# Output projection computed token-major straight into PSUM, with the attention copy and its transposes removed and the residual sum moved earlier

A Trainium2 kernel in raw Bass, reviewed for correctness before it was run.

## The reference

~~~python
import numpy as np
import jax
import jax.numpy as jnp
def _softmax(x, axis=-1):
    return jax.nn.softmax(x, axis=axis)
def _gelu(x):
    return jax.nn.gelu(x, approximate=True)
def _silu(x):
    return jax.nn.silu(x)
def _sigmoid(x):
    return jax.nn.sigmoid(x)
def _layernorm(x, axis=-1, eps=1e-05):
    m = jnp.mean(x, axis=axis, keepdims=True)
    v = jnp.var(x, axis=axis, keepdims=True)
    return (x - m) / jnp.sqrt(v + eps)
def _scatter_add(tgt, idx, src, axis=0):
    return tgt.at[idx].add(src)
def _segment_sum(src, seg, n):
    return jax.ops.segment_sum(src, seg, n)
kernel_name = 'mk_seq_postln_d1_jaxref_r4_38a46f'
def setup_inputs(seed: int=0):
    np.random.seed(seed)
    _w = jnp.asarray
    def _L0_attn_setup():
        import jax, jax.numpy as jnp
        import numpy as np
        H, KV, D = (8, 2, 64)
        RD = D // 4
        ROPE_THETA = 10000.0
        def _rope_cos_sin(seq_len, dtype):
            inv_freq = 1.0 / ROPE_THETA ** (jnp.arange(0, RD, 2, dtype=jnp.float32) / RD)
            pos = jnp.arange(seq_len, dtype=jnp.float32)
            freqs = pos[:, None] * inv_freq[None, :]
            emb = jnp.concatenate([freqs, freqs], axis=-1)
            return (jnp.cos(emb).astype(dtype), jnp.sin(emb).astype(dtype))
        def _apply_partial_rope(x, cos, sin):
            x_rot, x_pass = (x[..., :RD], x[..., RD:])
            half = RD // 2
            rot = jnp.concatenate([-x_rot[..., half:], x_rot[..., :half]], axis=-1)
            x_rot = x_rot * cos[None, None] + rot * sin[None, None]
            return jnp.concatenate([x_rot, x_pass], axis=-1)
        key = jax.random.key(seed)
        ks = jax.random.split(key, 5)
        B, S, hid = (4, 512, 256)
        s = 0.02
        return {'hidden_states': jax.random.normal(ks[0], (B, S, hid), jnp.float32), 'Wq': jax.random.normal(ks[1], (hid, H * D * 2), jnp.float32) * s, 'Wk': jax.random.normal(ks[2], (hid, KV * D), jnp.float32) * s, 'Wv': jax.random.normal(ks[3], (hid, KV * D), jnp.float32) * s, 'Wo': jax.random.normal(ks[4], (H * D, hid), jnp.float32) * s}
    _L0_attn_in = _L0_attn_setup()
    def _L0_ffn_setup():
        import jax, jax.numpy as jnp
        import numpy as np
        def _bitlinear(x, w_latent):
            scale = jax.lax.stop_gradient(jnp.clip(jnp.mean(jnp.abs(w_latent), axis=1, keepdims=True), 1e-05, None))
            tern = jnp.clip(jnp.round(w_latent / scale), -1.0, 1.0)
            w = w_latent + jax.lax.stop_gradient(tern - w_latent)
            return x @ (w * scale).T
        key = jax.random.key(seed)
        ks = jax.random.split(key, 6)
        dim, hidden, rank = (256, 1024, 16)
        B, S = (4, 1024)
        x = jax.random.normal(ks[0], (B, S, dim), dtype=jnp.float32)
        w_fc = 0.02 * jax.random.normal(ks[1], (hidden, dim), dtype=jnp.float32)
        w_proj = 0.02 * jax.random.normal(ks[2], (dim, hidden), dtype=jnp.float32)
        u = 0.02 * jax.random.normal(ks[3], (hidden, rank), dtype=jnp.float32)
        v = 0.02 * jax.random.normal(ks[4], (rank, dim), dtype=jnp.float32)
        fast_b = jax.random.normal(ks[5], (rank, rank), dtype=jnp.float32)
        gate = jnp.float32(0.05)
        return {'x': x, 'fast_b': fast_b, 'w_fc': w_fc, 'w_proj': w_proj, 'u': u, 'v': v, 'gate': gate}
    _L0_ffn_in = _L0_ffn_setup()
    _d = {'L0_attn_hidden_states': _L0_attn_in['hidden_states'], 'L0_attn_Wq': _L0_attn_in['Wq'], 'L0_attn_Wk': _L0_attn_in['Wk'], 'L0_attn_Wv': _L0_attn_in['Wv'], 'L0_attn_Wo': _L0_attn_in['Wo'], 'L0_ffn_fast_b': _L0_ffn_in['fast_b'], 'L0_ffn_w_fc': _L0_ffn_in['w_fc'], 'L0_ffn_w_proj': _L0_ffn_in['w_proj'], 'L0_ffn_u': _L0_ffn_in['u'], 'L0_ffn_v': _L0_ffn_in['v'], 'L0_ffn_gate': _L0_ffn_in['gate']}
    _x0 = _d['L0_attn_hidden_states']
    _d['L0_attn_hidden_states'] = jax.random.normal(jax.random.fold_in(jax.random.key(seed), 1), (2, 2048, 256), dtype=_x0.dtype)
    del _x0
    return _d
def reference(L0_attn_hidden_states, L0_attn_Wq, L0_attn_Wk, L0_attn_Wv, L0_attn_Wo, L0_ffn_fast_b, L0_ffn_w_fc, L0_ffn_w_proj, L0_ffn_u, L0_ffn_v, L0_ffn_gate):
    def _L0_attn_ref(hidden_states, Wq, Wk, Wv, Wo):
        import jax, jax.numpy as jnp
        import numpy as np
        H, KV, D = (8, 2, 64)
        RD = D // 4
        ROPE_THETA = 10000.0
        def _rope_cos_sin(seq_len, dtype):
            inv_freq = 1.0 / ROPE_THETA ** (jnp.arange(0, RD, 2, dtype=jnp.float32) / RD)
            pos = jnp.arange(seq_len, dtype=jnp.float32)
            freqs = pos[:, None] * inv_freq[None, :]
            emb = jnp.concatenate([freqs, freqs], axis=-1)
            return (jnp.cos(emb).astype(dtype), jnp.sin(emb).astype(dtype))
        def _apply_partial_rope(x, cos, sin):
            x_rot, x_pass = (x[..., :RD], x[..., RD:])
            half = RD // 2
            rot = jnp.concatenate([-x_rot[..., half:], x_rot[..., :half]], axis=-1)
            x_rot = x_rot * cos[None, None] + rot * sin[None, None]
            return jnp.concatenate([x_rot, x_pass], axis=-1)
        B, S, _ = hidden_states.shape
        G = H // KV
        qg = hidden_states @ Wq
        q, gate = (qg[..., :H * D], qg[..., H * D:])
        k = hidden_states @ Wk
        v = hidden_states @ Wv
        q = q.reshape(B, S, H, D).transpose(0, 2, 1, 3)
        k = k.reshape(B, S, KV, D).transpose(0, 2, 1, 3)
        v = v.reshape(B, S, KV, D).transpose(0, 2, 1, 3)
        cos, sin = _rope_cos_sin(S, q.dtype)
        q = _apply_partial_rope(q, cos, sin)
        k = _apply_partial_rope(k, cos, sin)
        qg4 = q.reshape(B, KV, G, S, D)
        scores = jnp.einsum('bkgsd,bktd->bkgst', qg4, k) / jnp.sqrt(jnp.asarray(D, q.dtype))
        attn = jax.nn.softmax(scores, axis=-1)
        out = jnp.einsum('bkgst,bktd->bkgsd', attn, v)
        out = out.reshape(B, H, S, D).transpose(0, 2, 1, 3).reshape(B, S, H * D)
        out = out * jax.nn.silu(gate)
        return out @ Wo
    def _L0_ffn_ref(x, fast_b, w_fc, w_proj, u, v, gate):
        import jax, jax.numpy as jnp
        import numpy as np
        def _bitlinear(x, w_latent):
            scale = jax.lax.stop_gradient(jnp.clip(jnp.mean(jnp.abs(w_latent), axis=1, keepdims=True), 1e-05, None))
            tern = jnp.clip(jnp.round(w_latent / scale), -1.0, 1.0)
            w = w_latent + jax.lax.stop_gradient(tern - w_latent)
            return x @ (w * scale).T
        h = _bitlinear(x, w_fc) + gate * (x @ v.T @ fast_b.T @ u.T)
        r = jnp.maximum(h, 0.0)
        return _bitlinear(r * r, w_proj)
    x = L0_attn_hidden_states
    x = _layernorm(x + _L0_attn_ref(x, L0_attn_Wq, L0_attn_Wk, L0_attn_Wv, L0_attn_Wo), axis=-1)
    x = _layernorm(x + _L0_ffn_ref(x, L0_ffn_fast_b, L0_ffn_w_fc, L0_ffn_w_proj, L0_ffn_u, L0_ffn_v, L0_ffn_gate), axis=-1)
    return x
_drawn_inputs = setup_inputs
def setup_inputs(seed=0):
    import zlib
    import numpy as np
    out = dict(_drawn_inputs(seed))
    spreads = {}
    factors = {'L0_attn_Wq': 8.0,
     'L0_attn_Wk': 8.0,
     'L0_attn_Wv': 8.0,
     'L0_attn_Wo': 8.0,
     'L0_ffn_fast_b': 8.0,
     'L0_ffn_u': 8.0,
     'L0_ffn_v': 8.0}
    for name, (base, spread) in spreads.items():
        noise = np.random.default_rng([zlib.crc32(name.encode()), seed]).standard_normal(out[name].shape)
        drawn = base * np.exp(spread * noise) if base else spread * noise
        out[name] = jnp.asarray(drawn.astype(out[name].dtype))
    for name, factor in factors.items():
        out[name] = (out[name] * factor).astype(out[name].dtype)
    return out
~~~

## The kernel before

This version passed the check below.

Parts that the change does not touch are left out, as marked.

~~~python
from contextlib import ExitStack
import numpy as np
import concourse.bass as bass
from concourse import mybir
F32 = mybir.dt.float32
F32R = mybir.dt.float32r
ALU = mybir.AluOpType
ACT = mybir.ActivationFunctionType
AX_X = mybir.AxisListType.X
P = 128
BATCH, SEQ, HID = 2, 2048, 256
HEADS, KVH, D = 8, 2, 64
ROT = D // 4
FFN, RANK = 1024, 16
EPS = 1e-5
CHUNK = 512
NCH = SEQ // CHUNK
PAIRS = HEADS // 2
UNITS = NCH * PAIRS
STEPS = SEQ // P
HC = HID // P
KEYCH = SEQ // CHUNK
TILES = CHUNK // P
PASSES = TILES * KEYCH
JT = FFN // P
STAGES = NCH + UNITS
RING = 4
SLOTS = 4
LEAD = 6
HEAD = 12
RECIP_STEPS = (4, 5, 8, 10)
PARTS = len(RECIP_STEPS)
AHEAD = 3
PRIME = 4
# ... lines 35 to 48 left out
def layer_kernel(nc, x, xT, wq, wk, wv, wo, fast_bT, w_fc, w_proj, uT, v_lr, gate, tables, ident_in, out):
    ctx = ExitStack()
    with ctx:
        def sb(name, shape, dt=F32):
            return ctx.enter_context(nc.sbuf_tensor(name, shape, dt))
        def ps(name, shape):
            return ctx.enter_context(nc.psum_tensor(name, shape, F32))
        def sem(name):
            return ctx.enter_context(nc.semaphore(name))
# ... lines 58 to 79 left out
        low_sb = sb("low_sb", [P, 2, CHUNK], F32R)
        probs = sb("probs", [P, RING, 2 * CHUNK])
        acc = sb("acc", [P, 2, 2 * CHUNK])
        maxp = sb("maxp", [P, 2, 2 * PASSES])
# ... lines 84 to 88 left out
        mv = sb("mv", [P, TILES, 2])
        var_eps = sb("var_eps", [P, TILES])
        std = sb("std", [P, TILES])
        rstd = sb("rstd", [P, TILES])
        scales = sb("scales", [P, 3, JT + HC])
        probs_halves = probs[:, :, :].rearrange("p r (h n) -> p r h n", h=2)
        acc_halves = acc[:, :, :].rearrange("p r (h n) -> p r h n", h=2)
        table = [tables_sb[:, i, :, :] for i in range(2)] + [probs_halves[:, i, :, :] for i in range(2)]
        raw = [raw_sb[:, i, :] for i in range(2)] + [probs_halves[:, 2, i, :] for i in range(2)]
        rot = [rot_sb[:, i, :] for i in range(2)] + [probs_halves[:, 3, i, :] for i in range(2)]
        high = [high_sb[:, i, :] for i in range(2)] + [acc_halves[:, i, 0, :].bitcast(F32R) for i in range(2)]
        low = [low_sb[:, i, :] for i in range(2)] + [acc_halves[:, i, 1, :].bitcast(F32R) for i in range(2)]
        attnT = probs[:, 0, :].rearrange("p (h n) -> p h n", h=HC)
        y1 = probs[:, 1, :].rearrange("p (i c) -> p i c", c=HID)
        x1s = [probs[:, 2 + i, :].rearrange("p (i c) -> p i c", c=HID) for i in range(2)]
        x1_high = low_sb[:, :, :]
        x1_low = high_sb[:, :, :]
        w_high, w_low = [ka[:, i, :].rearrange("p (h n) -> p h n", h=HC) for i in range(2)]
        y2 = oge[:, 0:2, :].rearrange("p a (b c) -> p (a b) c", c=HID)
        xres = acc[:, 0, :].rearrange("p (i c) -> p i c", c=HID)
        yout = acc[:, 1, :].rearrange("p (i c) -> p i c", c=HID)
        relu_ring = [raw[0], raw[1]] + [v_sb[:, i * TILES:(i + 1) * TILES, :].rearrange("p i n -> p (i n)")
                                        for i in range(2)]
        sq_high = qa[:, :, :, :].rearrange("p a h n -> p (a h) n")
        sq_low = qb[:, :, :, :].rearrange("p a h n -> p (a h) n")
        wfc_nat = og[:, 0:4, :].rearrange("p a (b c) -> p (a b) c", c=HID)
        wfc_w = og[:, 4:8, :].rearrange("p a (b c) -> p (a b) c", c=HID)
        wp_nat = og[:, 8:12, :].rearrange("p (a b) c -> p a (b c)", a=HC)
        wp_w = og[:, 12:16, :].rearrange("p (a b) c -> p a (b c)", a=HC)
        spare = oge[:, :, :].rearrange("p a n -> p (a n)")
        uT_sb = spare[0:RANK, 0:FFN]
        v_lr_sb = spare[0:RANK, FFN:FFN + HID]
        bv_sb = spare[0:RANK, FFN + HID:FFN + 2 * HID]
        fbT_sb = maxp[0:RANK, 0, 0:RANK]
# ... lines 123 to 139 left out
        m_placed = sem("m_placed")
        xres_loaded = sem("xres_loaded")
        y_stored = sem("y_stored")
        q_ready = sem("q_ready")
        v_ready = sem("v_ready")
        max_ready = sem("max_ready")
        mt_ready = sem("mt_ready")
        scores_ready = sem("scores_ready")
        pv_done = sem("pv_done")
        den_ready = sem("den_ready")
        gate_ready = sem("gate_ready")
        attn_ready = sem("attn_ready")
        tr_ready = sem("tr_ready")
        x1t_ready = sem("x1t_ready")
        ffn1_ready = sem("ffn1_ready")
        ffn2_ready = sem("ffn2_ready")
        w_rounded = sem("w_rounded")
        w_split = sem("w_split")
        x1t_split = sem("x1t_split")
        PE_SEMS = [q_ready, v_ready, max_ready, mt_ready, scores_ready, pv_done, den_ready, gate_ready,
                   attn_ready, tr_ready, x1t_ready, ffn1_ready, ffn2_ready]
        q_copied = sem("q_copied")
        v_copied = sem("v_copied")
        rounded = [sem(f"rounded{i}") for i in range(SLOTS)]
        probs_ready = sem("probs_ready")
        gate_copied = sem("gate_copied")
        o_copied = sem("o_copied")
        attn_copied = sem("attn_copied")
        x1t_copied = sem("x1t_copied")
        relu_done = sem("relu_done")
        std_done = sem("std_done")
        sq_rounded = sem("sq_rounded")
        ACT_SEMS = [q_copied, v_copied, *rounded, probs_ready, gate_copied, o_copied, attn_copied,
                    x1t_copied, relu_done, sq_rounded, std_done, w_rounded]
        maxed = sem("maxed")
        max8_done = sem("max8_done")
        m_copied = sem("m_copied")
        sum_b = sem("sum_b")
        den_used = sem("den_used")
        recip_done = sem("recip_done")
        ln_chain = sem("ln_chain")
        res_done = sem("res_done")
        y2_done = sem("y2_done")
        y2_summed = sem("y2_summed")
        sq_split = sem("sq_split")
# ... lines 185 to 187 left out
        DVE_SEMS = [maxed, max8_done, m_copied, sum_b, den_used, recip_done, ln_chain, res_done, sq_split, y2_summed,
                    y2_done, var_ready, x1_done, post_done, x1t_split]
        sum_a = sem("sum_a")
        og_step = sem("og_step")
# ... lines 192 to 194 left out
        POOL_SEMS = [w_split, sum_a, og_step, squared, *rope_step, *low_done]
# ... lines 196 to 198 left out
        FRONT = [("q", 0, 0, "dve"), ("k", 0, 1, "dve"), ("k", 1, 2, "pool"), ("k", 2, 3, "pool"),
                 ("k", 3, 0, "pool"), ("q", 1, 1, "pool"), ("q", 2, 0, "pool")]
        PRO = len(FRONT)
# ... lines 202 to 223 left out
        def rope_low(eng, stage, b):
            slot, i = stage[0], uses(stage, b)
            eng.wait_ge(rounded[slot], done(i + 1))
            eng.wait_ge(placed[slot], placed_before(stage, b))
            eng.tensor_tensor(low[slot], raw[slot], high[slot].bitcast(F32), ALU.subtract).then_inc(low_done[slot], 1)
        def add_exponentials(eng, ops, b, c, k, hd, summed, after=None):
# ... lines 230 to 235 left out
            if t == 1:
                eng.wait_ge(probs_ready, done(n + 1))
                eng.wait_ge(den_ready, done(b * UNITS + c * PAIRS + p - 1))
                ops.tensor_tensor(total, probs[:, (k - 1) % RING, cols], part, ALU.add).then_inc(summed, 2)
            elif t > 1:
                eng.wait_ge(probs_ready, done(n + 1))
                eng.wait_ge(summed, done(n))
                ops.tensor_tensor(total, total, part, ALU.add).then_inc(summed, 1)
        FRONT_BANKS = [misc, ob]
        MAX_PAIRS = [mx[:, :, :], sc[:, 2:4, :]]
        ROTARY_ROWS = slice(0, P, 4)
        block = ctx.enter_context(nc.Block())
        @block.sync
        def _(sp):
# ... lines 250 to 270 left out
            def swap_rows(stage, number, b):
                slot = stage[0]
                sp.wait_ge(q_copied, done(b * STAGES + number + 1))
                for to, frm in ((0, 4), (4, 0)):
                    sp.dma_start(rot[slot][to::8], raw[slot][frm::8]).then_inc(rot_placed[slot], 16)
# ... lines 276 to 306 left out
            with sp.Fori(0, BATCH) as b:
# ... lines 308 to 337 left out
                attention_steps(sp, step(b))
                def load_residual(c):
                    n = b * NCH + c
                    if c == 0:
                        sp.wait_ge(og_step, done(2 * UNITS * (b + 1)))
                    sp.wait_ge(res_done, done(n * TILES))
                    sp.dma_start(xres, x_tiles[:, n, :, :]).then_inc(xres_loaded, 16)
                load_residual(0)
                with sp.If(b < BATCH - 1):
                    sp.wait_ge(gate_ready, done((b + 1) * UNITS))
                    sp.dma_start(xT_sb[:, :, :], xT_v[:, :, SEQ:2 * SEQ]).then_inc(xT_loaded, 16)
                    for slot in range(2):
                        sp.dma_start(table[slot][ROTARY_ROWS], tables[ROTARY_ROWS, 0, :, :])\
                          .then_inc(tables_loaded[slot], 16)
                load_residual(1)
                for c in range(NCH):
                    n = b * NCH + c
                    sp.wait_ge(post_done, done(n + 1))
                    sp.dma_start(out_tiles[:, n, :, :], yout).then_inc(y_stored, 16)
                    if c + 2 < NCH:
                        load_residual(c + 2)
            sp.wait_ge(y_stored, 16 * (BATCH * NCH + 1))
        @block.tensor
        def _(pe):
            for s in PE_SEMS:
                pe.sem_inc(s, PRIME)
            pe.wait_ge(ffn_loaded, 16 * 6)
            nc.tensor.matmul(misc[0:RANK, 0:HID], fbT_sb, v_lr_sb, start=True, stop=True).then_inc(setup_pe, 1)
            pe.wait_ge(setup_act, 1)
            for j in range(JT):
                mm = nc.tensor.matmul(sc[:, j // 2, (j % 2) * HID:(j % 2 + 1) * HID],
                                      uT_sb[:, j * P:(j + 1) * P], bv_sb, start=True, stop=True)
            mm.then_inc(setup_pe, 1)
            pe.wait_ge(setup_dve, 1)
            banks = [mx[:, 0, :], mx[:, 1, :], ob[:, :], misc[:, :]]
            for h in range(HC):
                for j in range(JT):
                    tr = nc.tensor.transpose(banks[2 * h + j // 4][:, (j % 4) * P:(j % 4 + 1) * P],
                                             wfc_w[:, j, h * P:(h + 1) * P], ident[:, :])
            tr.then_inc(setup_pe, 1)
            pe.wait_ge(setup_dve, 2)
            for j in range(JT):
# ... lines 380 to 384 left out
            for i in range(2):
                mm = nc.tensor.matmul(misc[i * D:(i + 1) * D, 0:HID], ones[:, :], wp_scale[:, :],
                                      start=True, stop=True)
            mm.then_inc(setup_pe, 1)
            pe.wait_ge(setup_act, 3)
            def project(w, col, chunk, semaphore, bank=misc):
                for h in range(HC):
                    mm = nc.tensor.matmul(bank[:, :], w[:, h, col:col + P],
                                          xT_sb[:, h, bass.ds(chunk * CHUNK, CHUNK)],
                                          start=(h == 0), stop=(h == HC - 1))
                mm.then_inc(semaphore, 1)
            def v_group(g, b):
                if g >= 2:
                    pe.wait_ge(v_copied, done(b * TILES + g - 1))
                for i in range(TILES):
                    tile = g * TILES + i
                    for h in range(HC):
                        mm = nc.tensor.matmul(sc[:, g % 2, i * P:(i + 1) * P], xT_sb[:, h, tile * P:(tile + 1) * P],
                                              wv_sb[:, h, :], start=(h == 0), stop=(h == HC - 1))
                mm.then_inc(v_ready, 1)
            def pass_of_two_heads(banks, pair, j):
                queries = slice(j % TILES * P, (j % TILES + 1) * P)
# ... lines 407 to 418 left out
            def max_transpose(b, c, p):
                pe.wait_ge(max8_done, done(b * UNITS + c * PAIRS + p + 1))
                nc.tensor.transpose(misc[0:2 * TILES, 0:P], max8[:, :], ident[:, :]).then_inc(mt_ready, 1)
            def scores(b, c, k):
                p, t = k // STEPS, k % STEPS
                n = (b * UNITS + c * PAIRS) * STEPS + k
                keys, kv = slice(t * P, (t + 1) * P), p % PAIRS // 2
                if t == 0:
                    pe.wait_ge(m_placed, 16 * (b * UNITS + c * PAIRS + p + 2))
                pe.wait_ge(probs_ready, done(n - 1))
                for hd in range(2):
                    nc.tensor.matmul(sc[:, 2 * (k % 2) + hd, :], ka[:, kv, keys], qa[:, p % PAIRS, hd, :],
                                     start=True, stop=False)
                for hd in range(2):
                    mm = nc.tensor.matmul(sc[:, 2 * (k % 2) + hd, :], kb[:, kv, keys],
                                          qb[:, p % PAIRS, hd, :], start=False, stop=True)
                mm.then_inc(scores_ready, 1)
            def weighted_v(b, c, k):
                p, t = k // STEPS, k % STEPS
                n = (b * UNITS + c * PAIRS) * STEPS + k
                kv = p % PAIRS // 2
                pe.wait_ge(probs_ready, done(n + 1))
                if t == 0:
                    pe.wait_ge(o_copied, done(b * UNITS + c * PAIRS + p))
                for hd in range(2):
                    mm = nc.tensor.matmul(ob[hd * D:(hd + 1) * D, :], v_sb[:, t, kv * D:(kv + 1) * D],
                                          probs[:, k % RING, hd * CHUNK:(hd + 1) * CHUNK],
                                          start=(t == 0), stop=(t == STEPS - 1))
                mm.then_inc(pv_done, 1)
            def denominators(b, c, p):
                unit = b * UNITS + c * PAIRS + p
                pe.wait_ge(sum_a, done((unit + 1) * STEPS))
                pe.wait_ge(sum_b, done((unit + 1) * STEPS))
                for hd in range(2):
                    mm = nc.tensor.matmul(misc[hd * D:(hd + 1) * D, :], ones[:, :],
                                          acc[:, p % 2, hd * CHUNK:(hd + 1) * CHUNK], start=True, stop=True)
                mm.then_inc(den_ready, 1)
            def step(b):
                def emit(c, k):
# ... lines 458 to 472 left out
                    if t == 1 and not first(c, p):
                        pe.wait_ge(gate_copied, done(unit))
                        denominators(b, c, p - 1)
                    if t == 5 and has_q(c, p):
# ... lines 477 to 481 left out
                    if t == 11 and exists(c, p, 1):
                        if has_q(c, p):
                            pe.wait_ge(q_copied, done(b * STAGES + c * PAIRS + PRO + p + 1))
                        else:
                            pe.wait_ge(den_used, done(unit))
                        max_transpose(b, c, p + 1)
                    if t == 13:
                        if exists(c, p, 1):
                            pe.wait_ge(m_copied, done(unit + 2))
                        else:
                            pe.wait_ge(den_used, done(unit))
                        project(wqg_sb, HEADS * D + p % PAIRS * P, c, gate_ready)
                return emit
            def output_projection(n, c):
                pe.wait_ge(attn_copied, done(n * HC))
                if c >= 2:
                    pe.wait_ge(x1t_split, done((n - 1) * HC))
                for h in range(HC):
                    for p in range(PAIRS):
                        mm = nc.tensor.matmul(sc[:, h, :], wo_sb[:, p, h * P:(h + 1) * P],
                                              og[:, c * PAIRS + p, :], start=(p == 0), stop=(p == PAIRS - 1))
                    mm.then_inc(attn_ready, 1)
            def output_transposes(n):
                pe.wait_ge(attn_copied, done((n + 1) * HC))
                pe.wait_ge(res_done, done(n * TILES))
                for i in range(TILES):
                    for h in range(HC):
                        tr = nc.tensor.transpose(sc[:, 2 + i // 2, (i % 2) * HID + h * P:(i % 2) * HID + (h + 1) * P],
                                                 attnT[:, h, i * P:(i + 1) * P], ident[:, :])
                    if i % 2:
                        tr.then_inc(tr_ready, 1)
            def x1_transposes(n, x1, attention_copies):
                pe.wait_ge(x1_done, done((n + 1) * TILES))
                pe.wait_ge(attn_copied, done(attention_copies))
                for h in range(HC):
                    for i in range(TILES):
                        tr = nc.tensor.transpose(sc[:, h, i * P:(i + 1) * P], x1[:, i, h * P:(h + 1) * P], ident[:, :])
                    tr.then_inc(x1t_ready, 1)
            def ffn_up(n):
                for j in range(JT):
                    if j >= 2:
                        pe.wait_ge(relu_done, done(n * JT + j - 1))
                    else:
                        pe.wait_ge(relu_done, done(n * JT))
                    for w, x1t in ((w_high, x1_high), (w_low, x1_high), (w_high, x1_low)):
                        for h in range(HC):
                            if j == 0 and w is w_high:
                                pe.wait_ge(x1t_copied if x1t is x1_high else x1t_split, done(n * HC + h + 1))
                            mm = nc.tensor.matmul(mx[:, j % 2, :], w[:, h, j * P:(j + 1) * P], x1t[:, h, :],
                                                  start=(w is w_high and x1t is x1_high and h == 0),
                                                  stop=(x1t is x1_low and h == HC - 1))
                    mm.then_inc(ffn1_ready, 1)
            def ffn_down(n, hidden_tiles):
                for j in hidden_tiles:
# ... lines 536 to 538 left out
                    for i in range(TILES):
# ... lines 540 to 544 left out
                        if j == JT - 1 and i % 2:
                            mm.then_inc(ffn2_ready, 1)
            with pe.Fori(0, BATCH) as b:
                pe.wait_ge(xT_loaded, 16 * (b + 1))
                pe.wait_ge(y2_done, done(b * NCH * TILES))
                pe.wait_ge(weights_loaded, 16 * 4)
                def front_project(s):
                    what, n = FRONT[s][0:2]
                    if s >= 2:
                        pe.wait_ge(q_copied, done(b * STAGES + s - 1))
                    if what == "k":
                        project(wk_sb, 0, n, q_ready, FRONT_BANKS[s % 2])
# ... lines 557 to 581 left out
                for i in range(2):
                    front_pair(1, i)
                pe.wait_ge(q_copied, done(b * STAGES + PRO))
                max_transpose(b, 0, 0)
                for i in range(2, LEAD):
                    front_pair(1, i)
                pe.wait_ge(v_copied, done((b + 1) * TILES))
                scores(b, 0, 0)
                pe.wait_ge(maxed, done((b * UNITS + 1) * PASSES + LEAD))
                attention_steps(pe, step(b))
                pe.wait_ge(gate_copied, done((b + 1) * UNITS))
                denominators(b, NCH - 1, PAIRS - 1)
                first_n = b * NCH
                output_projection(first_n, 0)
                output_transposes(first_n)
                output_projection(first_n + 1, 1)
                x1_transposes(first_n, x1s[0], (first_n + 2) * HC)
                pe.wait_ge(w_split, done(4 * (b + 1)))
                for c in range(NCH):
                    ffn_up(first_n + c)
                    if c + 1 < NCH:
                        output_transposes(first_n + c + 1)
                    if c + 2 < NCH:
                        if c + 2 == NCH - 1:
                            pe.wait_ge(og_step, done(2 * UNITS * (b + 1)))
                        output_projection(first_n + c + 2, c + 2)
                    ffn_down(first_n + c, range(JT - 2))
                    if c + 1 < NCH:
                        x1_transposes(first_n + c + 1, x1s[(c + 1) % 2], (first_n + min(c + 3, NCH)) * HC)
                    ffn_down(first_n + c, range(JT - 2, JT))
        @block.scalar
        def _(act):
            for s in ACT_SEMS:
                act.sem_inc(s, PRIME)
            act.wait_ge(setup_pe, 1)
            nc.scalar.activation(bv_sb, misc[0:RANK, 0:HID], ACT.Copy, scale=gate_sb[0:RANK, 0:1]).then_inc(setup_act, 1)
            act.wait_ge(setup_pe, 3)
            for h in range(HC):
                for q, bank in enumerate(([mx[:, 0, :], mx[:, 1, :]], [ob[:, :], misc[:, :]])[h]):
                    last = nc.scalar.copy(wfcT[:, h, q * CHUNK:(q + 1) * CHUNK], bank)
            last.then_inc(setup_act, 1)
            act.wait_ge(setup_pe, 4)
            for q in range(4):
                nc.scalar.copy(wpT[:, 2 * q:2 * q + 2, :], sc[:, q, :].rearrange("p (a c) -> p a c", a=2))
            last = nc.scalar.copy(wp_scale[:, :], misc[:, 0:HID])
            last.then_inc(setup_act, 1)
            def copy_stage(stage, number, b, in_front=False):
# ... lines 629 to 633 left out
                bank = FRONT_BANKS[number % 2] if in_front else misc
                nc.scalar.copy(raw[slot], bank[:, :]).then_inc(q_copied, 1)
            def round_stage(stage, b):
                slot = stage[0]
# ... lines 638 to 640 left out
                act.wait_ge(placed[slot], placed_before(stage, b))
                nc.scalar.copy(high[slot], raw[slot]).then_inc(rounded[slot], 1)
            def copy_v(g, b):
                act.wait_ge(v_ready, done(b * TILES + g + 1))
                nc.scalar.copy(v_sb[:, g * TILES:(g + 1) * TILES, :],
                               sc[:, g % 2, :].rearrange("p (a c) -> p a c", a=TILES)).then_inc(v_copied, 1)
            def copy_o(b, c, p):
                unit = b * UNITS + c * PAIRS + p
                act.wait_ge(pv_done, done((unit + 1) * STEPS))
                act.wait_ge(og_step, done(2 * unit))
                nc.scalar.copy(o_sb, ob[:, :]).then_inc(o_copied, 1)
            def step(b):
                def emit(c, k):
# ... lines 654 to 659 left out
                    act.wait_ge(sum_b, done(n + 1 - RING))
                    nc.scalar.activation(probs[:, k % RING, :].rearrange("p (h n) -> p h n", h=2),
                                         sc[:, 2 * (k % 2):2 * (k % 2) + 2, :], ACT.Exp,
                                         scale=float(D) ** -0.5).then_inc(probs_ready, 1)
                    if t == 0 and not first(c, p):
                        copy_o(b, c, p - 1)
                    if t == 6 and has_q(c, p):
                        copy_stage(behind(p, c), PRO + c * PAIRS + p, b)
                    if t == 14:
                        act.wait_ge(gate_ready, done(unit + 1))
                        act.wait_ge(og_step, done(2 * unit))
                        nc.scalar.activation(e_sb, misc[:, :], ACT.Exp, scale=-1.0)
                        nc.scalar.copy(g_sb, misc[:, :]).then_inc(gate_copied, 1)
                    if t == 11 and has_q(c, p):
                        round_stage(behind(p, c), b)
                return emit
            def copy_attention(n):
                act.wait_ge(tr_ready, done(2 * n))
                for h in range(HC):
                    act.wait_ge(attn_ready, done(n * HC + h + 1))
                    nc.scalar.copy(attnT[:, h, :], sc[:, h, :]).then_inc(attn_copied, 1)
            def deviation(count):
                act.wait_ge(var_ready, done(count + 1))
                nc.scalar.activation(std[:, :], var_eps[:, :], ACT.Sqrt).then_inc(std_done, 1)
            def copy_x1(n):
                act.wait_ge(ffn1_ready, done(n * JT))
                for h in range(HC):
                    act.wait_ge(x1t_ready, done(n * HC + h + 1))
                    nc.scalar.copy(x1_high[:, h, :], sc[:, h, :]).then_inc(x1t_copied, 1)
            def relu(n, j):
                act.wait_ge(sq_split, done(n * JT + j + 1 - len(relu_ring)))
                act.wait_ge(ffn1_ready, done(n * JT + j + 1))
                nc.scalar.activation(relu_ring[j % 4], mx[:, j % 2, :], ACT.Relu).then_inc(relu_done, 1)
            def round_square(n, j):
                if j == 0:
                    act.wait_ge(ffn2_ready, done(2 * n))
                act.wait_ge(squared, done(n * JT + j + 1))
                nc.scalar.copy(sq_high[:, j, :], relu_ring[j % 4]).then_inc(sq_rounded, 1)
            with act.Fori(0, BATCH) as b:
                act.wait_ge(y2_summed, done(b * NCH))
# ... lines 700 to 712 left out
                front_round(3)
                front_round(4)
                copy_v(2, b)
                front_copy(6)
                copy_v(3, b)
                front_round(5)
                front_round(6)
                attention_steps(act, step(b))
                copy_o(b, NCH - 1, PAIRS - 1)
                for q in range(4):
                    h, cols = q // 2, slice(q % 2 * CHUNK, (q % 2 + 1) * CHUNK)
                    nc.scalar.copy(w_high[:, h, cols], wfcT[:, h, cols]).then_inc(w_rounded, 1)
                copy_attention(b * NCH)
                deviation(2 * b * NCH)
                copy_attention(b * NCH + 1)
                for c in range(NCH):
                    n = b * NCH + c
                    copy_x1(n)
                    for j in range(JT + 1):
                        if j < JT:
                            relu(n, j)
                        if j >= 1:
                            round_square(n, j - 1)
                        if j == JT // 2 and c >= 1:
                            deviation(2 * n)
                    if c + 1 < NCH:
                        deviation(2 * n + 1)
                    if c + 2 < NCH:
                        copy_attention(n + 2)
                deviation(2 * (b + 1) * NCH - 1)
        @block.gpsimd
        def _(pool):
            for s in POOL_SEMS:
                pool.sem_inc(s, PRIME)
            def gated(b, c, p):
                unit = b * UNITS + c * PAIRS + p
                pool.wait_ge(recip_done, done(PARTS * (unit + 1)))
                nc.gpsimd.tensor_tensor(e_sb, e_sb, g_sb, ALU.mult).then_inc(og_step, 1)
                pool.wait_ge(og_step, done(2 * unit + 1))
                pool.wait_ge(o_copied, done(unit + 1))
                nc.gpsimd.tensor_tensor(og[:, c * PAIRS + p, :], o_sb, e_sb, ALU.mult)\
                  .then_inc(og_step, 1)
            def step(b):
# ... lines 756 to 789 left out
        def _(dve):
# ... lines 791 to 802 left out
            full, half, neg = scales[:, 0, :], scales[:, 1, :], scales[:, 2, :]
            def thresholds(cols, w, count):
                link(nc.vector.tensor_reduce(full[:, cols], w, AX_X, ALU.add, apply_absolute_value=True))
                link(nc.vector.tensor_scalar(full[:, cols], full[:, cols], 1.0 / count, 1e-5, ALU.mult, ALU.max))
# ... lines 807 to 858 left out
            def fold_denominator(b, c, p):
                unit = b * UNITS + c * PAIRS + p
                dve.wait_ge(den_ready, done(unit + 1))
                dve.wait_ge(gate_copied, done(unit + 1))
                nc.vector.scalar_tensor_tensor(out=e_sb, in0=e_sb, scalar=1.0, in1=misc[:, :],
                                               op0=ALU.add, op1=ALU.mult).then_inc(den_used, 1)
# ... lines 865 to 887 left out
            LN_LINKS = 2 * TILES + 2
            setup_links = chain[0]
            def variances(count, src):
                base = setup_links + count * LN_LINKS
                end = TILES - 1
# ... lines 893 to 900 left out
                dve.wait_ge(ln_chain, done(base + 2 * TILES + 1))
                nc.vector.tensor_scalar_add(var_eps[:, end:TILES], mv[:, end:TILES, 1], EPS).then_inc(var_ready, 1)
            def normalise(count, src, dst, signal):
                dve.wait_ge(std_done, done(count + 1))
                nc.vector.reciprocal(rstd[:, :], std[:, :]).then_inc(ln_chain, 1)
                dve.wait_ge(ln_chain, done(setup_links + (count + 1) * LN_LINKS))
                for i in range(TILES):
                    last = nc.vector.tensor_scalar(dst[:, i, :], src[:, i, :], mv[:, i, 0:1], rstd[:, i:i + 1],
                                                   ALU.subtract, ALU.mult)
                    if signal is not None:
                        last.then_inc(signal, 1)
                return last
            def first_norm(n, c, count):
                dve.wait_ge(xres_loaded, 16 * (n + 1))
                for i in range(TILES):
                    if i % 2 == 0:
                        dve.wait_ge(tr_ready, done(2 * n + i // 2 + 1))
                    nc.vector.tensor_tensor(y1[:, i, :], sc[:, 2 + i // 2, (i % 2) * HID:(i % 2 + 1) * HID],
                                            xres[:, i, :], ALU.add).then_inc(res_done, 1)
                dve.wait_ge(res_done, done((n + 1) * TILES))
                variances(count, y1)
                normalise(count, y1, x1s[c % 2], x1_done)
            def second_sum(n, c, count):
                for i in range(TILES):
                    if i % 2 == 0:
                        dve.wait_ge(ffn2_ready, done(2 * n + i // 2 + 1))
                    bank = (ob if i < 2 else misc)[:, (i % 2) * HID:(i % 2 + 1) * HID]
                    nc.vector.tensor_tensor(y2[:, i, :], bank, wp_scale[:, :], ALU.mult).then_inc(y2_done, 1)
                for i in range(TILES):
                    dve.wait_ge(y2_done, done(n * TILES + i + 1))
                    last = nc.vector.tensor_tensor(y2[:, i, :], y2[:, i, :], x1s[c % 2][:, i, :], ALU.add)
                last.then_inc(y2_summed, 1)
                dve.wait_ge(y2_summed, done(n + 1))
                variances(count, y2)
            def second_norm(n, count):
                dve.wait_ge(y_stored, 16 * (n + 1))
                normalise(count, y2, yout, None).then_inc(post_done, 1)
            def split_x1(n):
                dve.wait_ge(ffn1_ready, done(n * JT))
                for h in range(HC):
                    dve.wait_ge(x1t_copied, done(n * HC + h + 1))
                    nc.vector.tensor_tensor(x1_low[:, h, :], sc[:, h, :], x1_high[:, h, :].bitcast(F32),
                                            ALU.subtract).then_inc(x1t_split, 1)
            def split_square(n, j):
                dve.wait_ge(sq_rounded, done(n * JT + j + 1))
                nc.vector.tensor_tensor(sq_low[:, j, :], relu_ring[j % 4], sq_high[:, j, :].bitcast(F32),
                                        ALU.subtract).then_inc(sq_split, 1)
            with dve.Fori(0, BATCH) as b:
                nc.vector.memset(probs[:, 3, :], 0.0).then_inc(rot_cleared, 1)
                def front_reduce(p, i):
                    if i == 0:
# ... lines 952 to 961 left out
                for i in range(PASSES):
                    front_reduce(0, i)
                final_max(b, 0, 0)
                for i in range(LEAD):
                    front_reduce(1, i)
                    if i == 0:
                        copy_max(b, 0, 0)
                attention_steps(dve, step(b))
                fold_denominator(b, NCH - 1, PAIRS - 1)
                for q in range(PARTS):
                    reciprocal(b, NCH - 1, PAIRS - 1, q)
                count = 2 * NCH * b
                first_norm(b * NCH, 0, count)
                for c in range(NCH):
                    n = b * NCH + c
                    split_x1(n)
                    if c >= 1:
                        second_sum(n - 1, c - 1, count + 2 * c)
                    for j in range(JT):
                        split_square(n, j)
                        if j == JT // 2 - 1 and c >= 1:
                            second_norm(n - 1, count + 2 * c)
                    if c + 1 < NCH:
                        first_norm(n + 1, c + 1, count + 2 * c + 1)
                second_sum((b + 1) * NCH - 1, NCH - 1, count + 2 * NCH - 1)
                second_norm((b + 1) * NCH - 1, count + 2 * NCH - 1)
def has_q(c, p):
    return not (isinstance(c, int) and c == NCH - 1 and p >= 1)
def raw_words(ap):
# ... lines 991 to 1006 left out
def kernel(**inputs):
# ... lines 1008 to 1022 left out
    aps = {k: nc.dram_tensor(f"in_{k}", v.shape, mybir.dt.from_np(v.dtype), kind="ExternalInput").ap()
           for k, v in arrays.items()}
    out = nc.dram_tensor("out_y", (BATCH * SEQ, HID), F32, kind="ExternalOutput").ap()
# ... lines 1026 to 1029 left out
~~~

## The change

The output projection now takes `og` as the stationary operand and `wo_sb` as the moving one, so its result lands token-major in PSUM. The transposed attention buffer, the ScalarE copies and eight PE transposes per chunk are no longer needed. The residual add becomes its own step, `first_sum`, which runs early in each chunk so that the projection banks are freed sooner. The residual load on the sync queue moves ahead of the output store to feed it.

~~~diff
--- before.py
+++ after.py
@@ -97,9 +97,8 @@
         raw = [raw_sb[:, i, :] for i in range(2)] + [probs_halves[:, 2, i, :] for i in range(2)]
         rot = [rot_sb[:, i, :] for i in range(2)] + [probs_halves[:, 3, i, :] for i in range(2)]
         high = [high_sb[:, i, :] for i in range(2)] + [acc_halves[:, i, 0, :].bitcast(F32R) for i in range(2)]
         low = [low_sb[:, i, :] for i in range(2)] + [acc_halves[:, i, 1, :].bitcast(F32R) for i in range(2)]
-        attnT = probs[:, 0, :].rearrange("p (h n) -> p h n", h=HC)
         y1 = probs[:, 1, :].rearrange("p (i c) -> p i c", c=HID)
         x1s = [probs[:, 2 + i, :].rearrange("p (i c) -> p i c", c=HID) for i in range(2)]
         x1_high = low_sb[:, :, :]
         x1_low = high_sb[:, :, :]
@@ -148,29 +147,27 @@
         pv_done = sem("pv_done")
         den_ready = sem("den_ready")
         gate_ready = sem("gate_ready")
         attn_ready = sem("attn_ready")
-        tr_ready = sem("tr_ready")
         x1t_ready = sem("x1t_ready")
         ffn1_ready = sem("ffn1_ready")
         ffn2_ready = sem("ffn2_ready")
         w_rounded = sem("w_rounded")
         w_split = sem("w_split")
         x1t_split = sem("x1t_split")
         PE_SEMS = [q_ready, v_ready, max_ready, mt_ready, scores_ready, pv_done, den_ready, gate_ready,
-                   attn_ready, tr_ready, x1t_ready, ffn1_ready, ffn2_ready]
+                   attn_ready, x1t_ready, ffn1_ready, ffn2_ready]
         q_copied = sem("q_copied")
         v_copied = sem("v_copied")
         rounded = [sem(f"rounded{i}") for i in range(SLOTS)]
         probs_ready = sem("probs_ready")
         gate_copied = sem("gate_copied")
         o_copied = sem("o_copied")
-        attn_copied = sem("attn_copied")
         x1t_copied = sem("x1t_copied")
         relu_done = sem("relu_done")
         std_done = sem("std_done")
         sq_rounded = sem("sq_rounded")
-        ACT_SEMS = [q_copied, v_copied, *rounded, probs_ready, gate_copied, o_copied, attn_copied,
+        ACT_SEMS = [q_copied, v_copied, *rounded, probs_ready, gate_copied, o_copied,
                     x1t_copied, relu_done, sq_rounded, std_done, w_rounded]
         maxed = sem("maxed")
         max8_done = sem("max8_done")
         m_copied = sem("m_copied")
@@ -351,12 +348,12 @@
                           .then_inc(tables_loaded[slot], 16)
                 load_residual(1)
                 for c in range(NCH):
                     n = b * NCH + c
+                    if c + 2 < NCH:
+                        load_residual(c + 2)
                     sp.wait_ge(post_done, done(n + 1))
                     sp.dma_start(out_tiles[:, n, :, :], yout).then_inc(y_stored, 16)
-                    if c + 2 < NCH:
-                        load_residual(c + 2)
             sp.wait_ge(y_stored, 16 * (BATCH * NCH + 1))
         @block.tensor
         def _(pe):
             for s in PE_SEMS:
@@ -492,28 +489,18 @@
                             pe.wait_ge(den_used, done(unit))
                         project(wqg_sb, HEADS * D + p % PAIRS * P, c, gate_ready)
                 return emit
             def output_projection(n, c):
-                pe.wait_ge(attn_copied, done(n * HC))
-                if c >= 2:
-                    pe.wait_ge(x1t_split, done((n - 1) * HC))
-                for h in range(HC):
-                    for p in range(PAIRS):
-                        mm = nc.tensor.matmul(sc[:, h, :], wo_sb[:, p, h * P:(h + 1) * P],
-                                              og[:, c * PAIRS + p, :], start=(p == 0), stop=(p == PAIRS - 1))
-                    mm.then_inc(attn_ready, 1)
-            def output_transposes(n):
-                pe.wait_ge(attn_copied, done((n + 1) * HC))
                 pe.wait_ge(res_done, done(n * TILES))
                 for i in range(TILES):
-                    for h in range(HC):
-                        tr = nc.tensor.transpose(sc[:, 2 + i // 2, (i % 2) * HID + h * P:(i % 2) * HID + (h + 1) * P],
-                                                 attnT[:, h, i * P:(i + 1) * P], ident[:, :])
-                    if i % 2:
-                        tr.then_inc(tr_ready, 1)
-            def x1_transposes(n, x1, attention_copies):
+                    for p in range(PAIRS):
+                        mm = nc.tensor.matmul(sc[:, 2 + i // 2, (i % 2) * HID:(i % 2 + 1) * HID],
+                                              og[:, c * PAIRS + p, i * P:(i + 1) * P], wo_sb[:, p, :],
+                                              start=(p == 0), stop=(p == PAIRS - 1))
+                    mm.then_inc(attn_ready, 1)
+            def x1_transposes(n, x1):
                 pe.wait_ge(x1_done, done((n + 1) * TILES))
-                pe.wait_ge(attn_copied, done(attention_copies))
+                pe.wait_ge(x1t_split, done(n * HC))
                 for h in range(HC):
                     for i in range(TILES):
                         tr = nc.tensor.transpose(sc[:, h, i * P:(i + 1) * P], x1[:, i, h * P:(h + 1) * P], ident[:, :])
                     tr.then_inc(x1t_ready, 1)
@@ -592,23 +579,20 @@
                 pe.wait_ge(gate_copied, done((b + 1) * UNITS))
                 denominators(b, NCH - 1, PAIRS - 1)
                 first_n = b * NCH
                 output_projection(first_n, 0)
-                output_transposes(first_n)
                 output_projection(first_n + 1, 1)
-                x1_transposes(first_n, x1s[0], (first_n + 2) * HC)
+                x1_transposes(first_n, x1s[0])
                 pe.wait_ge(w_split, done(4 * (b + 1)))
                 for c in range(NCH):
                     ffn_up(first_n + c)
-                    if c + 1 < NCH:
-                        output_transposes(first_n + c + 1)
                     if c + 2 < NCH:
                         if c + 2 == NCH - 1:
                             pe.wait_ge(og_step, done(2 * UNITS * (b + 1)))
                         output_projection(first_n + c + 2, c + 2)
                     ffn_down(first_n + c, range(JT - 2))
                     if c + 1 < NCH:
-                        x1_transposes(first_n + c + 1, x1s[(c + 1) % 2], (first_n + min(c + 3, NCH)) * HC)
+                        x1_transposes(first_n + c + 1, x1s[(c + 1) % 2])
                     ffn_down(first_n + c, range(JT - 2, JT))
         @block.scalar
         def _(act):
             for s in ACT_SEMS:
@@ -672,13 +656,8 @@
                         nc.scalar.copy(g_sb, misc[:, :]).then_inc(gate_copied, 1)
                     if t == 11 and has_q(c, p):
                         round_stage(behind(p, c), b)
                 return emit
-            def copy_attention(n):
-                act.wait_ge(tr_ready, done(2 * n))
-                for h in range(HC):
-                    act.wait_ge(attn_ready, done(n * HC + h + 1))
-                    nc.scalar.copy(attnT[:, h, :], sc[:, h, :]).then_inc(attn_copied, 1)
             def deviation(count):
                 act.wait_ge(var_ready, done(count + 1))
                 nc.scalar.activation(std[:, :], var_eps[:, :], ACT.Sqrt).then_inc(std_done, 1)
             def copy_x1(n):
@@ -721,11 +700,9 @@
                 copy_o(b, NCH - 1, PAIRS - 1)
                 for q in range(4):
                     h, cols = q // 2, slice(q % 2 * CHUNK, (q % 2 + 1) * CHUNK)
                     nc.scalar.copy(w_high[:, h, cols], wfcT[:, h, cols]).then_inc(w_rounded, 1)
-                copy_attention(b * NCH)
                 deviation(2 * b * NCH)
-                copy_attention(b * NCH + 1)
                 for c in range(NCH):
                     n = b * NCH + c
                     copy_x1(n)
                     for j in range(JT + 1):
@@ -736,10 +713,8 @@
                         if j == JT // 2 and c >= 1:
                             deviation(2 * n)
                     if c + 1 < NCH:
                         deviation(2 * n + 1)
-                    if c + 2 < NCH:
-                        copy_attention(n + 2)
                 deviation(2 * (b + 1) * NCH - 1)
         @block.gpsimd
         def _(pool):
             for s in POOL_SEMS:
@@ -909,15 +884,15 @@
                                                    ALU.subtract, ALU.mult)
                     if signal is not None:
                         last.then_inc(signal, 1)
                 return last
-            def first_norm(n, c, count):
+            def first_sum(n):
                 dve.wait_ge(xres_loaded, 16 * (n + 1))
                 for i in range(TILES):
-                    if i % 2 == 0:
-                        dve.wait_ge(tr_ready, done(2 * n + i // 2 + 1))
+                    dve.wait_ge(attn_ready, done(n * TILES + i + 1))
                     nc.vector.tensor_tensor(y1[:, i, :], sc[:, 2 + i // 2, (i % 2) * HID:(i % 2 + 1) * HID],
                                             xres[:, i, :], ALU.add).then_inc(res_done, 1)
+            def first_norm(n, c, count):
                 dve.wait_ge(res_done, done((n + 1) * TILES))
                 variances(count, y1)
                 normalise(count, y1, x1s[c % 2], x1_done)
             def second_sum(n, c, count):
@@ -970,12 +945,15 @@
                 fold_denominator(b, NCH - 1, PAIRS - 1)
                 for q in range(PARTS):
                     reciprocal(b, NCH - 1, PAIRS - 1, q)
                 count = 2 * NCH * b
+                first_sum(b * NCH)
                 first_norm(b * NCH, 0, count)
                 for c in range(NCH):
                     n = b * NCH + c
                     split_x1(n)
+                    if c + 1 < NCH:
+                        first_sum(n + 1)
                     if c >= 1:
                         second_sum(n - 1, c - 1, count + 2 * c)
                     for j in range(JT):
                         split_square(n, j)
~~~

## The check

The check is the build for the chip, then a run in the instruction-level simulator with its race detector on. The run must end, and the outputs must be finite and agree with the reference within bounds. The ways it can end:

A. it passes
B. a data race: two accesses to the same memory (SBUF, PSUM or DRAM) that nothing orders, a PSUM bank conflict among them
C. a semaphore race: a wait that different increments can meet, or an increment or clear that is not ordered with a wait and can change what the wait sees
D. deadlock or hang: instructions wait on each other for ever, whether the build finds the cycle, the simulator stops, or the run times out
E. NaN or inf turns up in an output or on the way
F. wrong values: finite, but they differ from the reference by more than the check allows
G. a read of memory that was never written or still holds another tile's data, or an access out of bounds
H. the build refuses the kernel: no space, an operand or instruction that the hardware rules do not allow, or a check of the builder such as low-precision accumulation
I. the chip stops the program with an error

## The review, before the run

`done(n)` is taken as n + PRIME, which fits the `sem_inc(s, PRIME)` lines. TILES = 4, HC = 2 and PAIRS = 4.

**PSUM banks `sc[:, 2]` and `sc[:, 3]` (highest risk).** PE writes them in `output_projection`, and VectorE reads them in `first_sum`. One `sc[:, k, :]` is 512 fp32, a whole 2 KiB bank. Tiles 0 and 1 share bank 2; tiles 2 and 3 share bank 3.

The old code signalled once per bank (`if i % 2: tr.then_inc(tr_ready, 1)`), and VectorE waited once per bank. The new code signals after each tile with `mm.then_inc(attn_ready, 1)`. VectorE waits `dve.wait_ge(attn_ready, done(n * TILES + i + 1))`.

For i = 0 that admits a read of `sc[:, 2, 0:256]` while PE may write `sc[:, 2, 256:512]` for tile 1. Tiles 2 and 3 do the same in bank 3. The Trainium skill's PSUM page says a PE write and a VectorE access to one bank and quadrant collide even at disjoint columns.

Does anything else order the pair?
- Chunk 1: `first_sum` follows `split_x1(n0)`. That waits on `x1t_copied`, which needs `x1_transposes(n0)`, and PE issues those after `output_projection(first_n + 1, 1)`. Ordered.
- Chunks 2 and 3: the same chain through `x1_transposes(n1)` and `x1_transposes(n2)`. Ordered.
- Chunk 0 of each batch: `first_sum(b * NCH)` follows the reciprocals directly. Its other wait, `xres_loaded`, leads back through `og_step` and `recip_done` to `den_ready`, which PE raises before the projection. Nothing orders tile 1's matmuls before the read of tile 0.

In practice the residual DMA may delay VectorE past the projection, but that is timing and not a semaphore. A detector that works on ordering reports it; one that looks only at overlap in time might not.

**PE reuse of those banks.** `pe.wait_ge(res_done, done(n * TILES))` waits for all four sums of the previous chunk. Safe. The last exponentials reading banks 2 and 3 were observed through `probs_ready` in `weighted_v`.

**Banks 0 and 1.** `x1_transposes` waits `x1t_split` at `done(n * HC)`. Each split follows the ScalarE copy, so both readers are finished. Safe.

**Counts.** `attn_ready` gets 4 per chunk and the wait goes up to 4n + 4. `res_done` stays at 4 per chunk. The visible code has no reference left to `tr_ready`, `attn_copied` or `attnT`.

**Deadlock.**
- `output_projection(n2)` needs `first_sum(n1)`, which runs after `split_x1(n0)` and before the squares. PE has issued everything that needs.
- `first_sum(n2)` needs the third residual load. SP issues it at c = 0, before waiting on `post_done`.
- `first_sum(n3)` needs the fourth load, which follows `post_done(n0)`. That is produced in VectorE's c = 1 trip, before c = 2.
- No cycle found.

**SBUF reuse.**
- `xres` is reloaded only after `res_done` for the previous chunk, with one load in flight. It is `acc[:, 0]` while `yout` is `acc[:, 1]`, so swapping load and store is safe.
- `y1` is rewritten by `first_sum(n + 1)` after `split_x1(n)`, which depends on `x1_done` and so on the last read of `y1`.
- `second_sum` and `second_norm` now fall between a chunk's first sum and its norm. They use `mv`, `y2` and `yout`, not `y1`.

**`og` readiness.** `gate_copied` at the final unit implies `og_step` through unit 14. The explicit wait covers chunk 3. Safe.

**Shapes and accumulation.** The stationary operand is [128, 128], the moving one [128, 256], the output [128, 256]. Tile 1's `start` clears the bank's written bits only after tile 0's group has closed, and the data stays. The sum is mathematically unchanged.

The least trusted place is the per-tile wait in `first_sum` for the first chunk of a batch.

A 17%, B 73%, C 1%, D 3%, E 1%, F 2%, G 1%, H 1%, I 1%.

Forecast: B.

## The result

The version failed with a data race.

~~~text
PsumBankConflict: PSUM bank conflict (core 0): DVE READ(sc) and the earlier PE WRITE(sc) both use PSUM bank 2, partitions 0-31, and nothing orders them: the earlier instruction is PE instruction #2251 and engine DVE is only synchronized with PE instructions through #2247. Two engines may not access one 2048-byte PSUM bank within the same 32-partition quadrant at the same time, reads included and whether or not their bytes overlap (here partitions 0-127 on PE and 0-127 on DVE): the bank is one single-ported RAM per partition and the hardware does not arbitrate. On trn2 the NEFF runs to completion and NRT reports TRAINIUM_NC_ERROR_TYPE_PSUM_COLLISION (NRT_EXEC_COMPLETED_WITH_ERR, code 1004), a colliding read can return corrupted data and a colliding Activation or DVE write is mostly dropped; measured for every pairing of a PE write, an Activation read or write and a DVE read or write in one block, clean across quadrants and across banks. Order the two with a semaphore wait, or put them on different banks. (neuron-cc's scheduler fences such pairs, in a pass concourse does not run; Tile serializes the accesses to each PSUM bank.)
Prior Instruction I-2823 :  PE Matmult out=[dt.float32@sc_set+1280:[[2048, 128], [1, 256]]] in=[dt.float32@wo_sb_set+768:[[1024, 128], [1, 256]], dt.float32@og_set+1664:[[8192, 128], [1, 128]]] start_tensor_calc=False stop_tensor_calc=True tile_size=(128, 128) tile_position=(0, 0)  update:S[attn_ready]++1
Current Instruction I-7933 : DVE TensorTensor wait:S[attn_ready]>=R[DVE_tmp_7930] out=[dt.float32@probs_set+1024:[[4096, 128], [1, 256]]] in=[dt.float32@sc_set+1024:[[2048, 128], [1, 256]], dt.float32@acc_set:[[2048, 128], [1, 256]]] op=AluOpType.add  update:S[res_done]++1
~~~

## The repair

A later version passed the same check. Against the failing version:

~~~diff
--- before.py
+++ after.py
@@ -490,19 +490,20 @@
                         project(wqg_sb, HEADS * D + p % PAIRS * P, c, gate_ready)
                 return emit
             def output_projection(n, c):
                 pe.wait_ge(res_done, done(n * TILES))
                 for i in range(TILES):
                     for p in range(PAIRS):
                         mm = nc.tensor.matmul(sc[:, 2 + i // 2, (i % 2) * HID:(i % 2 + 1) * HID],
                                               og[:, c * PAIRS + p, i * P:(i + 1) * P], wo_sb[:, p, :],
                                               start=(p == 0), stop=(p == PAIRS - 1))
-                    mm.then_inc(attn_ready, 1)
+                    if i % 2:
+                        mm.then_inc(attn_ready, 1)
             def x1_transposes(n, x1):
                 pe.wait_ge(x1_done, done((n + 1) * TILES))
                 pe.wait_ge(x1t_split, done(n * HC))
                 for h in range(HC):
                     for i in range(TILES):
                         tr = nc.tensor.transpose(sc[:, h, i * P:(i + 1) * P], x1[:, i, h * P:(h + 1) * P], ident[:, :])
                     tr.then_inc(x1t_ready, 1)
             def ffn_up(n):
                 for j in range(JT):
@@ -882,19 +883,20 @@
                 for i in range(TILES):
                     last = nc.vector.tensor_scalar(dst[:, i, :], src[:, i, :], mv[:, i, 0:1], rstd[:, i:i + 1],
                                                    ALU.subtract, ALU.mult)
                     if signal is not None:
                         last.then_inc(signal, 1)
                 return last
             def first_sum(n):
                 dve.wait_ge(xres_loaded, 16 * (n + 1))
                 for i in range(TILES):
-                    dve.wait_ge(attn_ready, done(n * TILES + i + 1))
+                    if i % 2 == 0:
+                        dve.wait_ge(attn_ready, done(2 * n + i // 2 + 1))
                     nc.vector.tensor_tensor(y1[:, i, :], sc[:, 2 + i // 2, (i % 2) * HID:(i % 2 + 1) * HID],
                                             xres[:, i, :], ALU.add).then_inc(res_done, 1)
             def first_norm(n, c, count):
                 dve.wait_ge(res_done, done((n + 1) * TILES))
                 variances(count, y1)
                 normalise(count, y1, x1s[c % 2], x1_done)
             def second_sum(n, c, count):
                 for i in range(TILES):
                     if i % 2 == 0:
~~~

## Which parts matter

Each of these was run through the same check:

- only the part of the repair at lines 499 to 499 (from `mm.then_inc(attn_ready, 1)`) of the failing version: deadlocked ("DeadlockException: Deadlock detected! / simulate(): machine quiescent with 43 timeline(s) still parked — deadlock: /   core 0 I-2839: parked on DeviceAcquire { device: Engine { engine: PE, component: WAIT_STAGE }, role: OTHER, parts: DeviceParts { mask: 65535, mode: 0 } }")
- only the part of the repair at lines 891 to 891 (from `dve.wait_ge(attn_ready, done(n * TILES + i + 1))`) of the failing version: failed with a data race, as before

## Why

**The lines.** `output_projection` writes four token tiles to `sc[:, 2 + i // 2, (i % 2) * HID:(i % 2 + 1) * HID]`. Tiles 0 and 1 share bank 2, and tiles 2 and 3 share bank 3. The change raises `mm.then_inc(attn_ready, 1)` after every tile. `first_sum` then waits `dve.wait_ge(attn_ready, done(n * TILES + i + 1))`, one count per tile.

The dependence is therefore tracked per tile, while the conflict rule is per bank and quadrant, and both accesses cover all 128 partitions. The replaced code raised `tr_ready` only for odd `i`, that is, once a bank was complete.

**How the message comes about.** The write is to `sc_set+1280`. A row of `sc` is 4 × 512 = 2048 elements, so 1280 = 2 × 512 + 256: bank 2, second half, tile 1. `og_set+1664` is 3 × 512 + 128, so `c * PAIRS + p` is 3 and `i` is 1: chunk 0, `p` = 3, tile 1. `stop_tensor_calc=True` agrees with the last matmul of that group.

The read is at `sc_set+1024`, bank 2, first half. Together with `probs_set+1024` (the start of `y1`) and `acc_set` (the start of `xres`), this is tile 0 of `first_sum`.

Its wait is met by tile 0's increment. The tool says DVE is synchronized through #2247 and that the write is #2251. The gap of four matches the four matmuls of tile 1. Nothing orders those four before the read.

**Why chunk 0.** `first_sum(b * NCH)` follows the reciprocals. Its residual load leads back only to PE work before the projection. The sums of chunks 1 to 3 follow `split_x1`, which is reached through `x1_transposes`, and PE issues those after the projection concerned. By the visible code they are ordered.

**The repair.** `if i % 2:` makes PE signal once per bank, after tile 1 and after tile 3. `dve.wait_ge(attn_ready, done(2 * n + i // 2 + 1))` under `if i % 2 == 0:` waits for that bank. Bank 2 is then read only when all its matmuls are finished; PE may still be writing bank 3, which is a different bank. This is a real ordering edge, not a silenced check, and the version with it passed.

Both halves are needed, as the runs of the parts show:

- **PE side alone deadlocks.** Two increments come per chunk, while VectorE still asks for four. In code order, PE runs `output_projection(first_n, 0)`, giving counts 1 and 2, and then `output_projection(first_n + 1, 1)`. That begins with `pe.wait_ge(res_done, done(n * TILES))`, which for `n` = 1 needs all four sums of chunk 0. VectorE, in `first_sum` of chunk 0, finishes tiles 0 and 1 and at `i` = 2 waits for count 3. Only PE's second projection can raise that count, so each waits for the other. The tool's printed line names an instruction parked on acquiring PE's wait stage; which waits hold PE and VectorE is worked out from the code.
- **VectorE side alone still races.** Count 1 still means only tile 0. By the arithmetic, count 2 would also admit a read of tile 2 when only tile 1 is finished.

No line of the repair is unrelated to the fault.

**Not settled.** The message does not show whether the two accesses overlapped in time.

## On a chip

Yes, it can do harm if the two accesses overlap: the Trainium skill's page on PSUM says that a TensorE write and a VectorE read in one bank and quadrant raise a collision error even at disjoint columns, and that colliding reads mostly return wrong data. Whether they would overlap here is not shown; the read also waits for the residual DMA, which might delay it past the projection.

## The review in hindsight

The review forecast B and named the exact pair: VectorE reading tile 0 in bank 2 while PE may still write tile 1 there.

Two steps decided it. The first was to compare the granularity of the old signal, once per bank, with the new one: "The new code signals after each tile". The second was to ask of every chunk "Does anything else order the pair?" It closed chunks 1 to 3 through `split_x1` and `x1_transposes`, then found for chunk 0 that the other wait, `xres_loaded`, leads back to `den_ready`, which PE raises before the projection. The tool's offsets decode to chunk 0, tile 1 against tile 0.

The review left one point open: whether the detector judges ordering or overlap in time. The message answers it. It calls the PE write "the earlier instruction" and objects because "nothing orders them".

Its findings of no deadlock and safe buffer reuse agree with the repaired version passing with only these lines changed. No real flaw shows.

## What to carry to other kernels

When a change makes a PSUM signal finer, check that each count still covers every write to the 2 KiB bank in the quadrants the reader touches; disjoint columns do not separate two engines. Trace the first trip separately, because later trips may be ordered by chains that the first one lacks. Change the increments and the waits that count them together: here one half alone deadlocked and the other half alone still raced.
